# A change to a kernel

A Trainium2 kernel in raw Bass. Each change is traced through the code before it is run; then its result is given, and at the end why.

## The inputs

From the reference program:

~~~python
kernel_name = 'mk_adaln_ffn_d1_seqx_r8_dcd929'
_drawn_inputs = setup_inputs
def setup_inputs(seed: int=0):
    np.random.seed(seed)
    _w = jnp.asarray
    def _rec_inputs():
        import jax
        import jax.numpy as jnp
        _rk = jax.random.key(seed)
        x = -1.394e-06 + 0.9999 * jax.random.normal(jax.random.fold_in(_rk, 1), (32, 32, 256), jnp.float32)
        _lenS = 32 - jax.random.randint(jax.random.fold_in(_rk, 7), (32,), 0, max(1, 32 // 4) + 1, jnp.int32)
        _lenS2 = 32 - jax.random.randint(jax.random.fold_in(_rk, 8), (32,), 0, max(1, 32 // 4) + 1, jnp.int32)
        cond_2048 = -0.00499425 + 1.0058 * jax.random.normal(jax.random.fold_in(_rk, 11), (32, 256), jnp.float32)
        return (x, cond_2048)
    x, cond_2048 = _rec_inputs()
    def _L0_cond_setup():
        import jax, jax.numpy as jnp
        import numpy as np
        B, T, D = (16, 128, 256)
        key = jax.random.key(seed)
        k0, k1, k2, k3 = jax.random.split(key, 4)
        scale = 1.0 / np.sqrt(D)
        return {'initial_state': jax.random.normal(k0, (B, D), jnp.float32), 'inputs': jax.random.normal(k1, (B, T, D), jnp.float32), 'W_ih': jax.random.normal(k2, (D, 3 * D), jnp.float32) * scale, 'W_hh': jax.random.normal(k3, (D, 3 * D), jnp.float32) * scale, 'b_ih': jnp.zeros((3 * D,), jnp.float32), 'b_hh': jnp.zeros((3 * D,), jnp.float32)}
    _L0_cond_all = _L0_cond_setup()
    _L0_cond_in = {k: v for k, v in _L0_cond_all.items() if k in ('W_ih', 'W_hh', 'b_ih', 'b_hh')}
    del _L0_cond_all
    def _L0_ffn_setup():
        import jax, jax.numpy as jnp
        import numpy as np
        B, S, D_IN, D_OUT = (4, 256, 256, 256)
        EPS = 1e-10
        key = jax.random.key(seed)
        kx, kw, kb = jax.random.split(key, 3)
        x = jax.random.normal(kx, (B, S, D_IN), dtype=jnp.float32)
        weight = jax.random.normal(kw, (D_OUT, D_IN), dtype=jnp.float32) * 0.02
        bias = jax.random.normal(kb, (D_OUT,), dtype=jnp.float32) * 0.02
        return {'x': x, 'weight': weight, 'bias': bias}
    _L0_ffn_all = _L0_ffn_setup()
    _L0_ffn_in = {k: v for k, v in _L0_ffn_all.items() if k in ('weight', 'bias')}
    del _L0_ffn_all
    return {'x': x, 'cond_2048': cond_2048, 'L0_cond_W_ih': _L0_cond_in['W_ih'], 'L0_cond_W_hh': _L0_cond_in['W_hh'], 'L0_cond_b_ih': _L0_cond_in['b_ih'], 'L0_cond_b_hh': _L0_cond_in['b_hh'], 'L0_ffn_weight': _L0_ffn_in['weight'], 'L0_ffn_bias': _L0_ffn_in['bias']}
def setup_inputs(seed=0):
    import zlib
    import numpy as np
    out = dict(_drawn_inputs(seed))
    spreads = {'L0_cond_b_ih': (0.0, 0.558), 'L0_cond_b_hh': (0.0, 0.8)}
    factors = {'L0_ffn_bias': 2.782}
    for name, (base, spread) in spreads.items():
        noise = np.random.default_rng([zlib.crc32(name.encode()), seed]).standard_normal(out[name].shape)
        drawn = base * np.exp(spread * noise) if base else spread * noise
        out[name] = jnp.asarray(drawn.astype(out[name].dtype))
    for name, factor in factors.items():
        out[name] = (out[name] * factor).astype(out[name].dtype)
    return out
~~~

## The kernel

This version passes the check below.

~~~python
from contextlib import ExitStack
import concourse.bass as bass
from concourse import mybir
F32 = mybir.dt.float32
ALU = mybir.AluOpType
ACT = mybir.ActivationFunctionType
P = 128
B, T, D = 32, 32, 256
BLOCKS = P // B
BW = D // BLOCKS
HALVES = 2
HW = BW // HALVES
GATES = 3
GROUP = BLOCKS
GROUPS = T // GROUP
RING = 2 * GROUP
LOOPS = T // RING - 2
EPS = 1e-10
LAST = GROUPS - 1
BANK = 512
FLAG_STEP = 2
SIDES = 3
PREPARE = 2
ROUNDS = (T - FLAG_STEP - 1) // RING
BIASES = 2 * GATES * BW
WARM = 1
BIAS_BANK = 1, 1
def gru_projection_kernel(nc, xT, x_rows, h0, w_ih, w_hh, w_hz, gate_biases, w_out, b_out, y_rows):
    with ExitStack() as ctx:
        def sb(name, shape):
            return ctx.enter_context(nc.sbuf_tensor(name, shape, F32))
        def pb(name, banks=1):
            return ctx.enter_context(nc.psum_tensor(name, [P, banks * BANK], F32))
        def sem(name):
            return ctx.enter_context(nc.semaphore(name))
        wi = sb("wi", [P, HALVES, BLOCKS, GATES * BW])
        wh = sb("wh", [P, HALVES, BLOCKS, 2 * BW])
        wh_z = sb("wh_z", [P, HALVES, BLOCKS, BW])
        wt = sb("wt", [P, HALVES, D])
        w_above = sb("w_above", [P, HALVES, D])
        w_ternary = sb("w_ternary", [P, HALVES, D])
        w_delta = sb("w_delta", [P, HALVES, D])
        w_abs = sb("w_abs", [P, HALVES, D])
        x_in = sb("x_in", [P, RING, HALVES, B])
        x_res = sb("x_res", [P, 2, D])
        y = sb("y", [P, 2, D])
        last_x = sb("last_x", [P, BW])
        last_bias = sb("last_bias", [P, BW])
        last_res = sb("last_res", [P, BW])
        last_y = sb("last_y", [P, BW])
        h_init = sb("h_init", [P, BW])
        factors = sb("factors", [P, BW, 2])
        addends = sb("addends", [P, BW, 2])
        states = sb("states", [P, BW, 2])
        hT_init = sb("hT_init", [P, HALVES, B])
        hT = sb("hT", [P, HALVES, RING, B])
        bias_row = ctx.enter_context(nc.sbuf_tensor("bias_row", [1, BLOCKS * BIASES], F32))
        biases = sb("biases", [P, 2, GATES, BW])
        gate_bias = sb("gate_bias", [P, GATES, BW])
        inputs = sb("inputs", [P, 2, GATES + 1, BW, 2])
        out_bias = sb("out_bias", [P, D])
        zeros = sb("zeros", [P, D])
        ones = sb("ones", [P, P])
        n_pre = sb("n_pre", [P, BW, 2])
        abs_sum = sb("abs_sum", [P, 1])
        above = sb("above", [P, 1])
        below = sb("below", [P, 1])
        minus_scale = sb("minus_scale", [P, 1])
        table = sb("table", [P, 1])
        ps_all = [pb(f"ps_gates{i}", GATES).rearrange("p (g w) -> p g w", g=GATES) for i in range(2)]
        ps_gates = [g[:, :, 0:2 * BW] for g in ps_all]
        ps_sums = [g[:, :, 1::2] for g in ps_gates]
        ps_r, ps_z, ps_n = ([g[:, k, :] for g in ps_sums] for k in range(GATES))
        ps_biases = ps_all[BIAS_BANK[0]][:, BIAS_BANK[1], 2 * BW:]
        ps_in = pb("ps_in")[:, 0:GATES * BW]
        ps_y = pb("ps_y")[:, 0:D]
        s_x = [sem(f"s_x{i}") for i in range(2)]
        s_res = [sem(f"s_res{i}") for i in range(2)]
        s_wi = [sem(f"s_wi{c}") for c in range(HALVES)]
        s_wh = [sem(f"s_wh{c}") for c in range(HALVES)]
        s_wz = sem("s_wz")
        s_wo = sem("s_wo")
        s_h0 = sem("s_h0")
        s_bias = sem("s_bias")
        s_biasp = sem("s_biasp")
        s_spread = sem("s_spread")
        s_obias = sem("s_obias")
        s_last_in = sem("s_last_in")
        s_last_res = sem("s_last_res")
        s_last_y = sem("s_last_y")
        s_stored = sem("s_stored")
        s_const = sem("s_const")
        s_flags = sem("s_flags")
        s_gbias = sem("s_gbias")
        s_gi = sem("s_gi")
        s_inputs = sem("s_inputs")
        s_seed = sem("s_seed")
        s_yseed = sem("s_yseed")
        s_rp = sem("s_rp")
        s_zp = sem("s_zp")
        s_rn = sem("s_rn")
        s_u = sem("s_u")
        s_addends = [sem(f"s_addends{c}") for c in range(HALVES)]
        s_npre = sem("s_npre")
        s_h = sem("s_h")
        s_hT = sem("s_hT")
        s_yp = sem("s_yp")
        s_y = sem("s_y")
        s_wt = sem("s_wt")
        s_abs = sem("s_abs")
        s_sum = sem("s_sum")
        block = ctx.enter_context(nc.Block())
        def peeled(t, *steps):
            return isinstance(t, int) and t in steps
        def known_below(t, bound):
            return isinstance(t, int) and t < bound
        def input_bank(t):
            return ps_y[:, 0:GATES * BW] if peeled(t, 1) else ps_in
        @block.sync
        def _(sp):
            def packed(rows):
                return rows.rearrange("b (j e) -> j b e", j=BLOCKS)
            def load_x(g, slot):
                sp.dma_start(x_in[:, slot * GROUP:(slot + 1) * GROUP, :, :].rearrange("p t c b -> p (t c b)"),
                             xT[:, bass.ds(g * GROUP * BW, GROUP * BW)]).then_inc(s_x[slot], 16)
            def load_residual(g, slot):
                sp.dma_start(x_res[:, slot, :], x_rows[bass.ds(g * P, P), :]).then_inc(s_res[slot], 16)
            def store(g, slot):
                sp.dma_start(y_rows[bass.ds(g * P, P), :], y[:, slot, :]).then_inc(s_stored, 16)
            load_x(0, 0)
            sp.dma_start(wi[:, 0].rearrange("p j n -> p (j n)"), w_ih[:, 0, :]).then_inc(s_wi[0], 16)
            sp.dma_start(wh[:, 0].rearrange("p j n -> p (j n)"), w_hh[:, 0, :]).then_inc(s_wh[0], 16)
            sp.wait_ge(s_wi[0], 16)
            sp.dma_start(wt[:, :, :], w_out).then_inc(s_wo, 16)
            load_x(1, 1)
            sp.dma_start(out_bias[:, :], b_out.to_broadcast([P, D])).then_inc(s_obias, 16)
            def period(g, slot, first=False, last=False):
                if not first:
                    sp.wait_ge(s_y, g - 1)
                    store(g - 2, slot)
                if not last:
                    sp.wait_ge(s_gi, (g + 1) * GROUP)
                    load_x(g + 2, slot)
                if not first:
                    sp.wait_ge(s_stored, 16 * (g - 1))
                load_residual(g, slot)
            for g in range(2):
                period(g, g, first=True)
            sp.dma_start(last_x[:, :], packed(x_rows[T * B - B:, :])).then_inc(s_last_in, 16)
            sp.dma_start(last_bias[:, :], b_out.rearrange("a (j e) -> j a e", j=BLOCKS)
                         .to_broadcast([BLOCKS, B, BW])).then_inc(s_last_in, 16)
            with sp.Fori(1, GROUPS // 2 - 1) as i:
                for slot in range(2):
                    period(2 * i + slot, slot)
            for g in range(GROUPS - 2, GROUPS):
                period(g, g % 2, last=True)
            sp.wait_ge(s_y, LAST)
            store(LAST - 1, (LAST - 1) % 2)
            sp.wait_ge(s_y, LAST + 1)
            sp.dma_start(y_rows[LAST * P:T * B - B, :], y[0:P - B, LAST % 2, :]).then_inc(s_stored, 16)
            sp.wait_ge(s_y, LAST + 2)
            sp.dma_start(packed(y_rows[T * B - B:, :]), last_y[:, :]).then_inc(s_stored, 16)
            sp.wait_ge(s_stored, 16 * (GROUPS + 1))
        @block.scalar
        def _(act):
            act.dma_start(bias_row[:, :], gate_biases.rearrange("j a n -> a (j n)")).then_inc(s_bias, 16)
            act.dma_start(h_init[:, :], h0).then_inc(s_h0, 16)
            act.dma_start(wi[:, 1].rearrange("p j n -> p (j n)"), w_ih[:, 1, :]).then_inc(s_wi[1], 16)
            act.dma_start(wh[:, 1].rearrange("p j n -> p (j n)"), w_hh[:, 1, :]).then_inc(s_wh[1], 16)
            act.dma_start(wh_z[:, :].rearrange("p c j n -> p c (j n)"), w_hz).then_inc(s_wz, 16)
            act.wait_ge(s_const, 1)
            act.activation(table[:, :], zeros[:, 0:1], ACT.Sigmoid)
            def seed(s):
                act.activation(ps_sums[s % 2], inputs[:, s % 2, 1:, :, 1], ACT.Copy).then_inc(s_seed, 1)
            def seed_y():
                act.activation(ps_y, out_bias[:, :], ACT.Copy).then_inc(s_yseed, 1)
            def step(t, s, rounds):
                act.wait_ge(s_rp, t + 1)
                act.activation(inputs[:, s % 2, 0, :, 0], ps_r[s % 2], ACT.Sigmoid).then_inc(s_rn, 1)
                act.wait_ge(s_zp, t + 1)
                act.activation(factors[:, :, 1], ps_z[s % 2], ACT.Sigmoid, scale=-1.0).then_inc(s_u, 1)
                for c in range(HALVES):
                    act.wait_ge(s_npre, HALVES * t + c + 1)
                    act.activation(addends[:, c * HW:(c + 1) * HW, 0], n_pre[:, c * HW:(c + 1) * HW, 1],
                                   ACT.Tanh).then_inc(s_addends[c], 1)
                if not peeled(t, T - 1):
                    act.wait_ge(s_inputs, t + 2)
                    if not known_below(t, 1):
                        act.wait_ge(s_u, t)
                    seed(s + 1)
                if known_below(t, 1):
                    act.wait_ge(s_wo, 16)
                    act.activation(w_abs[:, :, :], wt[:, :, :], ACT.Abs, accum_out=abs_sum[:, :]).then_inc(s_abs, 1)
                if peeled(t, FLAG_STEP + 1):
                    act.wait_ge(s_obias, 16)
                    act.wait_ge(s_flags, 7)
                    seed_y()
                elif s % GROUP == 2 and not known_below(t, GROUP):
                    act.wait_ge(s_y, 2 * rounds + s // GROUP)
                    seed_y()
            act.wait_ge(s_flags, 6)
            act.wait_ge(s_inputs, 1)
            seed(0)
            for t in range(RING):
                step(t, t, 0)
            with act.Fori(1, LOOPS + 1) as i:
                for k in range(RING):
                    step(RING * i + k, k, i)
            for t in range(T - RING, T):
                step(t, t % RING, t // RING)
        @block.tensor
        def _(pe):
            def tiles(bank, stationary, w, c0, c1, start=False, stop=True, seeded=True):
                for j in range(BLOCKS):
                    done = pe.matmul(bank[j * B:(j + 1) * B, :], stationary, w[:, j, c0:c1],
                                     start=start, stop=stop, tile_position=(0, j * B), skip_group_check=seeded)
                return done
            def input_product(t, s, rounds):
                if s % GROUP == 0:
                    pe.wait_ge(s_x[s // GROUP % 2], 16 * (rounds + 1))
                if not known_below(t, 2):
                    pe.wait_ge(s_inputs, t)
                for c in range(HALVES):
                    if known_below(t, 1):
                        pe.wait_ge(s_wi[c], 16)
                    done = tiles(input_bank(t), x_in[:, s % RING, c, :], wi[:, c], 0, GATES * BW,
                                 start=c == 0, stop=c == 1, seeded=False)
                done.then_inc(s_gi, 1)
            def hidden_product(t, s):
                old = hT_init[:, :, :] if known_below(t, 1) else hT[:, :, (s - 1) % RING, :]
                for c in range(HALVES):
                    pe.wait_ge(s_hT, HALVES * t + c + 1)
                    if known_below(t, 1):
                        pe.wait_ge(s_wh[c], 16)
                    if c == 0:
                        pe.wait_ge(s_seed, t + 1)
                    done = tiles(ps_r[s % 2], old[:, c], wh[:, c], BW, 2 * BW)
                done.then_inc(s_rp, 1)
                for c in range(HALVES):
                    done = tiles(ps_n[s % 2], old[:, c], wh[:, c], 0, BW)
                done.then_inc(s_rn, 1)
                if known_below(t, 1):
                    pe.wait_ge(s_wz, 16)
                for c in range(HALVES):
                    done = tiles(ps_z[s % 2], old[:, c], wh_z[:, c], 0, BW)
                done.then_inc(s_zp, 1)
            def project(slot, c):
                return pe.matmul(ps_y, hT[:, c, slot * GROUP:(slot + 1) * GROUP, :].rearrange("p t b -> p (t b)"),
                                 wt[:, c, :], start=False, stop=True, skip_group_check=True)
            def project_early(slot, c):
                for q in range(GROUP - 1):
                    done = pe.matmul(ps_y[q * B:(q + 1) * B, :], hT[:, c, slot * GROUP + q, :], wt[:, c, :],
                                     start=False, stop=True, tile_position=(0, q * B), skip_group_check=True)
                return done
            def set_flags(bank, start=True):
                pe.matmul(bank, zeros[:, 0:P], zeros[:, 0:bank.shape[1]],
                          start=start, stop=True, skip_group_check=True).then_inc(s_flags, 1)
            def step(t, s, rounds, first=None):
                hidden_product(t, s)
                if not peeled(t, T - 2, T - 1):
                    input_product(t + 2, (s + 2) % RING, rounds + (s + 2) // RING)
                if peeled(t, 1):
                    pe.wait_ge(s_inputs, 2)
                    pe.wait_ge(s_abs, 1)
                    pe.matmul(ps_y[:, 0:1], ones[:, :], abs_sum[:, :], start=True, stop=True).then_inc(s_sum, 1)
                if peeled(t, FLAG_STEP):
                    pe.wait_ge(s_wt, SIDES)
                    set_flags(ps_y)
                if peeled(t, T - 1):
                    pe.wait_ge(s_yseed, GROUPS)
                    for c in range(HALVES):
                        done = project_early(LAST % 2, c)
                    done.then_inc(s_yp, 1)
                elif s % GROUP < HALVES and not known_below(t, GROUP):
                    c = s % GROUP
                    if c == 0:
                        pe.wait_ge(s_yseed, 2 * rounds + s // GROUP)
                    if first in range(GROUP, GROUP + HALVES):
                        pe.wait_ge(s_wt, SIDES + 2 * HALVES + 2 * (c + 1))
                    done = project((s // GROUP + 1) % 2, c)
                    if c == HALVES - 1:
                        done.then_inc(s_yp, 1)
            def spread_biases():
                for j in range(BLOCKS):
                    done = pe.matmul(ps_biases[j * B:(j + 1) * B, :], ones[0:1, 0:B],
                                     bias_row[0:1, j * BIASES:(j + 1) * BIASES], start=True, stop=True,
                                     tile_position=(0, j * B), skip_group_check=True)
                done.then_inc(s_biasp, 1)
            def keep_warm():
                pe.matmul(ps_y, zeros[:, 0:P], zeros[:, :], start=True, stop=True, skip_group_check=True)
            pe.wait_ge(s_const, 1)
            for i, gates in enumerate(ps_gates):
                for k in range(GATES):
                    if (i, k) != BIAS_BANK:
                        set_flags(gates[:, k, :])
            pe.wait_ge(s_const, 2)
            pe.wait_ge(s_bias, 16)
            spread_biases()
            for _ in range(WARM):
                keep_warm()
            input_product(0, 0, 0)
            pe.wait_ge(s_spread, 1)
            set_flags(ps_gates[BIAS_BANK[0]][:, BIAS_BANK[1], :])
            input_product(1, 1, 0)
            for t in range(FLAG_STEP + 1):
                step(t, t, 0)
            with pe.Fori(0, ROUNDS) as i:
                for k in range(FLAG_STEP + 1, FLAG_STEP + 1 + RING):
                    step(RING * i + k, k % RING, i + k // RING, first=k)
            for t in range(FLAG_STEP + 1 + ROUNDS * RING, T):
                step(t, t % RING, t // RING)
            ps_last = ps_gates[T % 2][:, 0, 0:BW]
            for c in range(HALVES):
                pe.wait_ge(s_hT, HALVES * T + c + 1)
                done = tiles(ps_last, hT[:, c, (T - 1) % RING, :], wt[:, c].rearrange("p (j e) -> p j e", j=BLOCKS),
                             0, BW, start=c == 0, stop=c == 1, seeded=False)
            done.then_inc(s_last_y, 1)
        @block.vector
        def _(dve):
            halves = [slice(c * HW, (c + 1) * HW) for c in range(HALVES)]
            def take_inputs(t, s):
                dve.wait_ge(s_gi, t + 1)
                if not known_below(t, 2):
                    dve.wait_ge(s_seed, t - 1)
                dve.tensor_tensor(inputs[:, s % 2, 0:GATES, :, 1], input_bank(t).rearrange("p (g e) -> p g e", g=GATES),
                                  gate_bias[:, :, :], ALU.add).then_inc(s_inputs, 1)
            def read_out(g, rounds, slot):
                dve.wait_ge(s_yp, g + 1)
                dve.wait_ge(s_res[slot], 16 * (rounds + 1))
                dve.tensor_tensor(y[:, slot, :], ps_y, x_res[:, slot, :], ALU.add).then_inc(s_y, 1)
            def step(t, s, rounds):
                if peeled(t, *range(PREPARE, PREPARE + 2 + HALVES)):
                    prepare_w_out(t - PREPARE)
                if peeled(t, T - 1):
                    dve.wait_ge(s_last_in, 32)
                    dve.tensor_tensor(last_res[:, :], last_x[:, :], last_bias[:, :], ALU.add).then_inc(s_last_res, 1)
                dve.wait_ge(s_rn, 2 * (t + 1))
                for c, half in enumerate(halves):
                    dve.tensor_tensor_scan(n_pre[:, half, :].rearrange("p e k -> p (e k)"),
                                           ps_gates[s % 2][:, GATES - 1, c * BW:(c + 1) * BW],
                                           inputs[:, s % 2, 0, half, :].rearrange("p e k -> p (e k)"),
                                           0.0, ALU.mult, ALU.add).then_inc(s_npre, 1)
                dve.wait_ge(s_u, t + 1)
                for c, half in enumerate(halves):
                    dve.scalar_tensor_tensor(addends[:, half, 1], factors[:, half, 1], 1.0,
                                             h_init[:, half] if known_below(t, 1) else states[:, half, 1],
                                             ALU.subtract, ALU.mult, reverse0=True).then_inc(s_addends[c], 1)
                for c, half in enumerate(halves):
                    dve.wait_ge(s_addends[c], 2 * (t + 1))
                    pairs = [a[:, half, :].rearrange("p e k -> p (e k)") for a in (states, factors, addends)]
                    dve.tensor_tensor_scan(*pairs, 0.0, ALU.mult, ALU.add).then_inc(s_h, 1)
                for c, half in enumerate(halves):
                    dve.wait_ge(s_h, HALVES * t + c + 1)
                    dve.transpose(hT[:, c, s % RING, :], states[:, half, 1]).then_inc(s_hT, 1)
                if not peeled(t, T - 2, T - 1):
                    take_inputs(t + 2, s)
                if s % GROUP == HALVES - 1 and not known_below(t, GROUP):
                    slot = (s // GROUP + 1) % 2
                    read_out(2 * rounds + s // GROUP - 1, rounds - slot, slot)
            def prepare_w_out(part):
                if part == 0:
                    dve.wait_ge(s_sum, 1)
                    for side, factor, plus in ((above, 0.5, 0.5 * EPS), (below, -0.5, -0.5 * EPS), (minus_scale, -1.0, 0.0)):
                        dve.tensor_scalar(side[:, :], ps_y[:, 0:1], factor / (D * D), plus,
                                          ALU.mult, ALU.add).then_inc(s_wt, 1)
                    dve.wait_ge(s_wt, 1)
                    for c in range(HALVES):
                        dve.tensor_scalar(w_above[:, c], wt[:, c], above[:, :], None, ALU.is_gt).then_inc(s_wt, 1)
                elif part == 1:
                    for c in range(HALVES):
                        dve.wait_ge(s_wt, SIDES + c + 1)
                        dve.scalar_tensor_tensor(w_ternary[:, c], wt[:, c], below[:, :], w_above[:, c],
                                                 ALU.is_lt, ALU.subtract).then_inc(s_wt, 1)
                else:
                    c = part - 2
                    dve.wait_ge(s_wt, SIDES + 2 * HALVES)
                    dve.scalar_tensor_tensor(w_delta[:, c], w_ternary[:, c], minus_scale[:, :], wt[:, c],
                                             ALU.mult, ALU.subtract).then_inc(s_wt, 1)
                    dve.wait_ge(s_wt, SIDES + 2 * HALVES + 2 * c + 1)
                    dve.tensor_tensor(wt[:, c], wt[:, c], w_delta[:, c], ALU.add).then_inc(s_wt, 1)
            dve.memset(zeros[:, :], 0.0).then_inc(s_const, 1)
            dve.memset(ones[:, :], 1.0).then_inc(s_const, 1)
            dve.memset(factors[:, :, 0], 0.0).then_inc(s_const, 1)
            dve.wait_ge(s_biasp, 1)
            dve.tensor_copy(biases[:, :, :, :].rearrange("p i g e -> p (i g e)"), ps_biases).then_inc(s_spread, 1)
            dve.wait_ge(s_spread, 1)
            dve.tensor_tensor(gate_bias[:, 1:3, :], biases[:, 0, 1:3, :], biases[:, 1, 1:3, :], ALU.add).then_inc(s_gbias, 1)
            dve.tensor_copy(gate_bias[:, 0, :], biases[:, 0, 0, :]).then_inc(s_gbias, 1)
            for i in range(2):
                dve.tensor_copy(inputs[:, i, GATES, :, 1], biases[:, 1, 0, :]).then_inc(s_gbias, 1)
            dve.wait_ge(s_gbias, 4)
            dve.wait_ge(s_h0, 16)
            for c in range(HALVES):
                dve.transpose(hT_init[:, c, :], h_init[:, halves[c]]).then_inc(s_hT, 1)
            take_inputs(0, 0)
            take_inputs(1, 1)
            for t in range(RING):
                step(t, t, 0)
            with dve.Fori(1, LOOPS + 1) as i:
                for k in range(RING):
                    step(RING * i + k, k, i)
            for t in range(T - RING, T):
                step(t, t % RING, t // RING)
            early = slice(0, P - B)
            dve.wait_ge(s_yp, GROUPS)
            dve.wait_ge(s_res[LAST % 2], 16 * GROUPS // 2)
            dve.tensor_tensor(y[early, LAST % 2, :], ps_y[early, :], x_res[early, LAST % 2, :],
                              ALU.add).then_inc(s_y, 1)
            dve.wait_ge(s_last_y, 1)
            dve.wait_ge(s_last_res, 1)
            dve.tensor_tensor(last_y[:, :], ps_gates[T % 2][:, 0, 0:BW], last_res[:, :], ALU.add).then_inc(s_y, 1)
def _transposed(rows):
    rows = rows.reshape(BLOCKS, HALVES, HW, *rows.shape[1:])
    return rows.transpose(0, 2, 1, *range(3, rows.ndim)).reshape(P, HALVES, *rows.shape[3:])
def _by_block(w, order):
    w = w.reshape(*w.shape[:-1], GATES, BLOCKS, BW)[..., order, :, :]
    return w.swapaxes(-3, -2).reshape(*w.shape[:-3], len(order) * D)
def kernel(x, cond_2048, L0_cond_W_ih, L0_cond_W_hh, L0_cond_b_ih, L0_cond_b_hh, L0_ffn_weight, L0_ffn_bias):
    import concourse.bacc as bacc
    import numpy as np
    from concourse.bass_utils import run_bass_kernel_spmd
    x, h0, w_ih, w_hh, b_ih, b_hh, w_out, b_out = (
        np.asarray(a) for a in (x, cond_2048, L0_cond_W_ih, L0_cond_W_hh, L0_cond_b_ih, L0_cond_b_hh,
                                L0_ffn_weight, L0_ffn_bias))
    r, z, n = range(GATES)
    laid_out = {
        "xT": _transposed(x.transpose(2, 1, 0)).swapaxes(1, 2).reshape(P, T * BW),
        "x_rows": x.swapaxes(0, 1).reshape(T * B, D),
        "h0": h0.reshape(B, BLOCKS, BW).swapaxes(0, 1).reshape(P, BW),
        "w_ih": _by_block(_transposed(w_ih), [n, r, z]),
        "w_hh": _by_block(_transposed(w_hh), [n, r]),
        "w_hz": _by_block(_transposed(w_hh), [z]),
        "gate_biases": np.concatenate([_by_block(b, [n, r, z]).reshape(BLOCKS, 1, GATES * BW) for b in (b_ih, b_hh)],
                                      axis=2),
        "w_out": _transposed(w_out.T),
        "b_out": b_out.reshape(1, D),
    }
    nc = bacc.Bacc("TRN2", target_bir_lowering=False, num_devices=1)
    arrays, args = {}, []
    for name, a in laid_out.items():
        arrays[name] = np.ascontiguousarray(a)
        args.append(nc.dram_tensor(name, a.shape, mybir.dt.from_np(a.dtype), kind="ExternalInput").ap())
    y_rows = nc.dram_tensor("y_rows", (T * B, D), F32, kind="ExternalOutput").ap()
    gru_projection_kernel(nc, *args, y_rows)
    got = run_bass_kernel_spmd(nc, [arrays], core_ids=[0]).results[0]["y_rows"]
    return np.ascontiguousarray(np.asarray(got).reshape(T, B, D).swapaxes(0, 1))
~~~

## The check

Each version is built for the chip and then run in the instruction-level simulator with its race detector on. The run must end, and the outputs must be finite and agree with the reference within bounds. A version can fail by a data race, a semaphore race, a deadlock, NaN or inf, wrong values, a read of memory that it has not written, or a refusal by the build. The simulator fills memory that was never written with NaN and refuses most reads of bytes that still belong to an earlier tile.

## Change 1, to the kernel above

~~~diff
--- before.py
+++ after.py
@@ -19,9 +19,11 @@
 LAST = GROUPS - 1
 BANK = 512
 FLAG_STEP = 2
+W_READY = 9, 11
 SIDES = 3
 PREPARE = 2
-ROUNDS = (T - FLAG_STEP - 1) // RING
+PEELED = GROUP
+ROUNDS = (T - PEELED) // RING
 BIASES = 2 * GATES * BW
 WARM = 1
 BIAS_BANK = 1, 1
@@ -87,6 +89,7 @@
         s_obias = sem("s_obias")
         s_last_in = sem("s_last_in")
         s_last_res = sem("s_last_res")
+        s_res_bias = sem("s_res_bias")
         s_last_y = sem("s_last_y")
         s_stored = sem("s_stored")
         s_const = sem("s_const")
@@ -195,8 +198,11 @@
                     act.wait_ge(s_obias, 16)
                     act.wait_ge(s_flags, 7)
                     seed_y()
-                elif s % GROUP == 2 and not known_below(t, GROUP):
-                    act.wait_ge(s_y, 2 * rounds + s // GROUP)
+                elif peeled(t, T - 2):
+                    act.wait_ge(s_y, LAST)
+                    seed_y()
+                elif s % GROUP == 1 and not known_below(t, 2 * GROUP) and not peeled(t, T - 3):
+                    act.wait_ge(s_y, 2 * rounds + s // GROUP - 1)
                     seed_y()
             act.wait_ge(s_flags, 6)
             act.wait_ge(s_inputs, 1)
@@ -244,9 +250,9 @@
                 for c in range(HALVES):
                     done = tiles(ps_z[s % 2], old[:, c], wh_z[:, c], 0, BW)
                 done.then_inc(s_zp, 1)
-            def project(slot, c):
+            def project(slot, c, start=False):
                 return pe.matmul(ps_y, hT[:, c, slot * GROUP:(slot + 1) * GROUP, :].rearrange("p t b -> p (t b)"),
-                                 wt[:, c, :], start=False, stop=True, skip_group_check=True)
+                                 wt[:, c, :], start=start, stop=True, skip_group_check=True)
             def project_early(slot, c):
                 for q in range(GROUP - 1):
                     done = pe.matmul(ps_y[q * B:(q + 1) * B, :], hT[:, c, slot * GROUP + q, :], wt[:, c, :],
@@ -267,16 +273,23 @@
                     pe.wait_ge(s_wt, SIDES)
                     set_flags(ps_y)
                 if peeled(t, T - 1):
-                    pe.wait_ge(s_yseed, GROUPS)
+                    pe.wait_ge(s_yseed, GROUPS - 1)
                     for c in range(HALVES):
                         done = project_early(LAST % 2, c)
                     done.then_inc(s_yp, 1)
-                elif s % GROUP < HALVES and not known_below(t, GROUP):
-                    c = s % GROUP
+                elif peeled(t, T - GROUP, T - GROUP + 1):
+                    c = t - (T - GROUP)
+                    if c == 0:
+                        pe.wait_ge(s_y, LAST - 1)
+                    done = project((LAST - 1) % 2, c, start=c == 0)
+                    if c == HALVES - 1:
+                        done.then_inc(s_yp, 1)
+                elif s % GROUP >= GROUP - HALVES and not known_below(t, GROUP) and not peeled(t, T - 2):
+                    c = s % GROUP - (GROUP - HALVES)
                     if c == 0:
                         pe.wait_ge(s_yseed, 2 * rounds + s // GROUP)
-                    if first in range(GROUP, GROUP + HALVES):
-                        pe.wait_ge(s_wt, SIDES + 2 * HALVES + 2 * (c + 1))
+                    if first in range(2 * GROUP - HALVES, 2 * GROUP):
+                        pe.wait_ge(s_wt, W_READY[c])
                     done = project((s // GROUP + 1) % 2, c)
                     if c == HALVES - 1:
                         done.then_inc(s_yp, 1)
@@ -302,12 +315,12 @@
             pe.wait_ge(s_spread, 1)
             set_flags(ps_gates[BIAS_BANK[0]][:, BIAS_BANK[1], :])
             input_product(1, 1, 0)
-            for t in range(FLAG_STEP + 1):
+            for t in range(PEELED):
                 step(t, t, 0)
             with pe.Fori(0, ROUNDS) as i:
-                for k in range(FLAG_STEP + 1, FLAG_STEP + 1 + RING):
+                for k in range(PEELED, PEELED + RING):
                     step(RING * i + k, k % RING, i + k // RING, first=k)
-            for t in range(FLAG_STEP + 1 + ROUNDS * RING, T):
+            for t in range(PEELED + ROUNDS * RING, T):
                 step(t, t % RING, t // RING)
             ps_last = ps_gates[T % 2][:, 0, 0:BW]
             for c in range(HALVES):
@@ -329,8 +342,13 @@
                 dve.wait_ge(s_res[slot], 16 * (rounds + 1))
                 dve.tensor_tensor(y[:, slot, :], ps_y, x_res[:, slot, :], ALU.add).then_inc(s_y, 1)
             def step(t, s, rounds):
-                if peeled(t, *range(PREPARE, PREPARE + 2 + HALVES)):
+                if peeled(t, *range(PREPARE, RING)):
                     prepare_w_out(t - PREPARE)
+                if peeled(t, T - GROUP):
+                    dve.wait_ge(s_obias, 16)
+                    dve.wait_ge(s_res[(LAST - 1) % 2], 16 * GROUPS // 2)
+                    dve.tensor_tensor(x_res[:, (LAST - 1) % 2, :], x_res[:, (LAST - 1) % 2, :], out_bias[:, :],
+                                      ALU.add).then_inc(s_res_bias, 1)
                 if peeled(t, T - 1):
                     dve.wait_ge(s_last_in, 32)
                     dve.tensor_tensor(last_res[:, :], last_x[:, :], last_bias[:, :], ALU.add).then_inc(s_last_res, 1)
@@ -354,30 +372,47 @@
                     dve.transpose(hT[:, c, s % RING, :], states[:, half, 1]).then_inc(s_hT, 1)
                 if not peeled(t, T - 2, T - 1):
                     take_inputs(t + 2, s)
-                if s % GROUP == HALVES - 1 and not known_below(t, GROUP):
+                if peeled(t, T - GROUP + 1):
+                    dve.wait_ge(s_res_bias, 1)
+                    read_out(LAST - 1, GROUPS // 2 - 1, (LAST - 1) % 2)
+                elif s % GROUP == GROUP - 1 and not known_below(t, GROUP) and not peeled(t, T - 1):
                     slot = (s // GROUP + 1) % 2
                     read_out(2 * rounds + s // GROUP - 1, rounds - slot, slot)
             def prepare_w_out(part):
+                def is_above(c):
+                    dve.tensor_scalar(w_above[:, c], wt[:, c], above[:, :], None, ALU.is_gt).then_inc(s_wt, 1)
+                def ternary(c):
+                    dve.scalar_tensor_tensor(w_ternary[:, c], wt[:, c], below[:, :], w_above[:, c],
+                                             ALU.is_lt, ALU.subtract).then_inc(s_wt, 1)
+                def delta(c):
+                    dve.scalar_tensor_tensor(w_delta[:, c], w_ternary[:, c], minus_scale[:, :], wt[:, c],
+                                             ALU.mult, ALU.subtract).then_inc(s_wt, 1)
+                def total(c):
+                    dve.tensor_tensor(wt[:, c], wt[:, c], w_delta[:, c], ALU.add).then_inc(s_wt, 1)
                 if part == 0:
                     dve.wait_ge(s_sum, 1)
                     for side, factor, plus in ((above, 0.5, 0.5 * EPS), (below, -0.5, -0.5 * EPS), (minus_scale, -1.0, 0.0)):
                         dve.tensor_scalar(side[:, :], ps_y[:, 0:1], factor / (D * D), plus,
                                           ALU.mult, ALU.add).then_inc(s_wt, 1)
                     dve.wait_ge(s_wt, 1)
-                    for c in range(HALVES):
-                        dve.tensor_scalar(w_above[:, c], wt[:, c], above[:, :], None, ALU.is_gt).then_inc(s_wt, 1)
+                    is_above(0)
                 elif part == 1:
-                    for c in range(HALVES):
-                        dve.wait_ge(s_wt, SIDES + c + 1)
-                        dve.scalar_tensor_tensor(w_ternary[:, c], wt[:, c], below[:, :], w_above[:, c],
-                                                 ALU.is_lt, ALU.subtract).then_inc(s_wt, 1)
+                    is_above(1)
+                    dve.wait_ge(s_wt, SIDES + 1)
+                    ternary(0)
+                elif part == 2:
+                    dve.wait_ge(s_wt, SIDES + 2)
+                    ternary(1)
+                elif part == 3:
+                    dve.wait_ge(s_wt, SIDES + 3)
+                    delta(0)
+                elif part == 4:
+                    dve.wait_ge(s_wt, W_READY[0] - 1)
+                    total(0)
                 else:
-                    c = part - 2
-                    dve.wait_ge(s_wt, SIDES + 2 * HALVES)
-                    dve.scalar_tensor_tensor(w_delta[:, c], w_ternary[:, c], minus_scale[:, :], wt[:, c],
-                                             ALU.mult, ALU.subtract).then_inc(s_wt, 1)
-                    dve.wait_ge(s_wt, SIDES + 2 * HALVES + 2 * c + 1)
-                    dve.tensor_tensor(wt[:, c], wt[:, c], w_delta[:, c], ALU.add).then_inc(s_wt, 1)
+                    delta(1)
+                    dve.wait_ge(s_wt, W_READY[1] - 1)
+                    total(1)
             dve.memset(zeros[:, :], 0.0).then_inc(s_const, 1)
             dve.memset(ones[:, :], 1.0).then_inc(s_const, 1)
             dve.memset(factors[:, :, 0], 0.0).then_inc(s_const, 1)
~~~

### Trace

1. The hunks in order.
 - Constants: `W_READY = 9, 11`; `PEELED = 4`; `ROUNDS = 28 // 8 = 3`.
 - New semaphore `s_res_bias`.
 - ScalarE: `seed_y()` moves from s%4==2 to s%4==1 for t>=8, skips t=29, and gains a case at t=30. This touches `ps_y`, `s_y`, `s_yseed`.
 - TensorE: `project` takes `start`; its steps move to s%4 in {2,3}; a special pair at t=28,29; `s_yseed` target 7 at t=31; new `s_wt` waits; the loop starts at 4.
 - VectorE: `x_res` slot 0 gains `out_bias` at t=28; `read_out` moves to s%4==3 plus t=29; `prepare_w_out` spreads over steps 2 to 7.

2. TensorE trips. Python steps are 0..3, the loop covers t=4..11, 12..19, 20..27, then 28..31. In the loop s=k%8 and rounds=i+k//8. `input_product` at k=6 has slot 0 and rounds i+1: for t=8 it waits `s_x[0]` >= 32, the second load of slot 0. Correct. Flag step 2 remains in the Python part.

3. Which group is projected when? t=6: s//4=1, slot (1+1)%2=0, group 0. t=10: s=2, slot 1, group 1. t=26,27: s=2,3, slot 1, group 5. t=28,29: `(LAST - 1) % 2`=0, group 6, steps 24..27. At t=28 the hidden product has waited `s_hT` for both halves of step 27, so all columns exist. t=30 is excluded; t=31 does rows of steps 28..30 from slot 1. Every group is covered once.

4. Seeds against waits. Seeds occur at t=3, 9, 13, 17, 21, 25, 30: seven. TensorE waits `2 * rounds + s // GROUP`: t=6 gives 1, t=10 gives 2, t=14 gives 3, t=26 gives 6; t=31 waits `GROUPS - 1`=7. Group 6 has no seed and uses `start=c == 0`. The counts agree.

5. Can a seed overwrite a result not yet read? t=9 waits `2*1 + 0 - 1`=1, the read of group 0; t=13 waits 2; t=25 waits 5, the reads of groups 0..4; t=30 waits 7, groups 0..6. The first wait is on `s_flags` 7, and that flag matmul follows `s_wt` 3, the three VectorE reads of the absolute sum. Each seed is behind the previous readout, which is itself behind `s_yp`.

6. Readouts. t=7: g=0, `s_yp` 1, `s_res[0]` 16. t=11: s=3, rounds 1, slot 1, g=1, `s_res[1]` 16. t=27: g=5, slot 1, `rounds - slot` 2, so `s_res[1]` 48, the third load. t=29: g=6, `s_yp` 7, `s_res[0]` 64. The tail waits `s_yp` 8, and TensorE increments at t=7,...,27, 29, 31, eight in all. `s_y` ends at 9 in the same order that SP uses (7, 8, 9).

7. Does the later projection leave `hT` exposed? Group g is read through TensorE step 4g+7, and VectorE overwrites its first slot at step 4g+8. The readout at VectorE step 4g+7 waits `s_yp` for the last of these matmuls, and comes before the transposes of step 4g+8. For g=0: read at 6,7; slot 0 rewritten at 8, after the wait for `s_yp` 1. Group 5's slot 4 is rewritten at 28, after the readout at 27. Closed by `dve.wait_ge(s_yp, g + 1)`.

8. `ps_y` at t=28. `pe.wait_ge(s_y, LAST - 1)`, 6, is met by the readout of group 5. The last seed before it, the sixth, was waited for at t=26. `start=True` on half 0 clears the bits of this bank over all four quadrants and overwrites columns 0..255; half 1 finds the bits set and adds. The Trainium skill's PSUM page states that ScalarE writes leave the bits unchanged, so at t=31 the matmuls of `project_early` add onto the seed of t=30. Rows 96..127 are not stored by the early path.

9. Bias for group 6. At t=28 VectorE waits `s_obias` 16 and `s_res[0]` 64 (loads 0, 2, 4, 6), then adds in place with identical patterns. No later DMA writes slot 0 of `x_res`. The readout waits `s_res_bias` 1, which makes the same-engine read safe. The result is projection plus x plus bias, with only rounding order changed. Both operands are fp32 SBUF, 128 partitions from 0.

10. Ternary counts. Part 0: three sides, `is_above(0)` → 4. Part 1: `is_above(1)` → 5, waits 4, `ternary(0)` → 6. Part 2 waits 5, `ternary(1)` → 7. Part 3 waits 6, `delta(0)` → 8. Part 4 waits 8, `total(0)` → 9. Part 5: `delta(1)` → 10, waits 10, `total(1)` → 11. `W_READY` matches.

11. Do the two unguarded operations read stale values? `is_above(1)` needs `above`, covered by the wait for 1 in part 0. `delta(1)` needs `ternary(1)`, number 7; part 4's wait for 8 covers it, as all increments come from VectorE in order. `total(0)` overwrites `wt` half 0 after wait 8, past its readers; the ScalarE reader is behind `s_sum`. `total(1)` waits for `delta(1)`. All six parts fall in t=2..7, inside the Python-unrolled steps.

12. TensorE reads `wt` half 0 at t=6 after 9 and half 1 at t=7 after 11. VectorE raises these at the start of its steps 6 and 7, with waits only on its own increments, so no cycle arises. In later trips these waits are already met.

13. Deadlock over step 7: VectorE takes inputs 9 (TensorE `s_gi` 10, issued before the projection), then waits `s_yp` 1. TensorE's projection needs `s_yseed` 1 from ScalarE step 3 and weights already done. Free. At t=28 TensorE needs VectorE step 27, which needs TensorE's projection at 27 and residual 5. VectorE step 28 needs residual 6, for which SP needs `s_y` 5 (step 23) and store 4. At t=30 ScalarE needs step 29's readout, which needs TensorE 29. No loop.

14. SP with later readouts: period g waits `s_y` g-1, raised at VectorE step 4g-1; `load_x(g + 2)` is needed at TensorE step 4g+6. Period 5: `s_y` 4 at step 19, load of group 7 needed at step 26. The `y` slot is free because the residual load g is issued only after `s_stored` 16(g-1), and the readout waits for that load. For the final store, nine increments give 144, as awaited.

15. Nothing found is open. The riskiest new access is the later read of the `hT` ring against its rewrite eight steps on; the readout's `dve.wait_ge(s_yp, g + 1)` at s%4==3 closes it. The unseeded group 6 is closed by `pe.wait_ge(s_y, LAST - 1)` and `s_res_bias`. The forecast is a pass.

Verdict before the run: it passes the check (chance of passing: 93 in 100).

### Result

The version passed the check. It also gave the right result on a Trainium2 chip.

## Why change 1 passed

A near version read memory that it had not written, or went out of bounds:

~~~text
RuntimeError: Attempt to read data for sbuf tensor hT (id: 26) accessed memory that's uninitialized
~~~

From that version to this one:

~~~diff
--- before.py
+++ after.py
@@ -23,5 +23,6 @@
 SIDES = 3
 PREPARE = 2
-ROUNDS = (T - FLAG_STEP - 1) // RING
+PEELED = GROUP
+ROUNDS = (T - PEELED) // RING
 BIASES = 2 * GATES * BW
 WARM = 1
@@ -315,10 +316,10 @@
             set_flags(ps_gates[BIAS_BANK[0]][:, BIAS_BANK[1], :])
             input_product(1, 1, 0)
-            for t in range(FLAG_STEP + 1):
+            for t in range(PEELED):
                 step(t, t, 0)
             with pe.Fori(0, ROUNDS) as i:
-                for k in range(FLAG_STEP + 1, FLAG_STEP + 1 + RING):
+                for k in range(PEELED, PEELED + RING):
                     step(RING * i + k, k % RING, i + k // RING, first=k)
-            for t in range(FLAG_STEP + 1 + ROUNDS * RING, T):
+            for t in range(PEELED + ROUNDS * RING, T):
                 step(t, t % RING, t // RING)
             ps_last = ps_gates[T % 2][:, 0, 0:BW]
~~~

The likeliest break was TensorE's new projection branch: `s % GROUP >= GROUP - HALVES and not known_below(t, GROUP)`. `known_below` is true only for a Python int, so inside `pe.Fori` its guard is lost for the symbolic `t`. This rule comes from the code.

The near version keeps `FLAG_STEP + 1` = 3 peeled steps, so the loop's first trip begins at k=3. There s=3, c=1, rounds=0. `pe.wait_ge(s_yseed, 0)` is not even issued, since c is 1, and k=3 is outside `range(2 * GROUP - HALVES, 2 * GROUP)`, so no `s_wt` wait either. `project((s // GROUP + 1) % 2, c)` then reads slot 1, ring positions 4..7 of `hT`, which steps 4..7 have yet to write. The message names `hT` as uninitialized; the matmul is identified from the differing lines.

`PEELED = GROUP` keeps t=3 a Python int, so the guard holds. The loop covers 4..27, with 28..31 peeled. The original kernel also looped from 3, but its branch was `s % GROUP < HALVES`, false at s=3.

Elsewhere, `s_yseed` and `s_wt` order the inputs, `s_yp` orders the projections before their readouts, which precede `hT` reuse on VectorE, and `s_y` 6 precedes group 6's `start=True` matmul.

The trace in hindsight. The decisive facts are in steps 2 and 3: the loop starts at t=4 and the first projection comes at t=6. Neither asks why three peeled steps no longer suffice, so the lost `known_below` guard at k=3 goes unexamined.

Step 7 overreaches: "Group g is read through TensorE step 4g+7" holds for groups 0..5; group 6 is read at 28 and 29, as step 3 says. Its `hT` slots are not rewritten, so the conclusion stands.

The other counts recompute: seven seeds, eight `s_yp` increments, `s_wt` reaching 11 and `s_stored` 144. The passing check settles the seed, bias and ordering doubts for the simulator; the separate chip result was also right.

To carry over. When work moves to other residues of an unrolled step, recheck where the hardware loop begins: a guard true only for Python ints vanishes on the symbolic first trip.
